# A change to a kernel

A Trainium2 kernel in raw Bass. Each change is traced through the code before it is run; then its result is given, and at the end why.

## The inputs

The reference program's inputs, by name, type and shape:

~~~text
L0_attn_hidden_states: float32 [2, 1024, 256]
L0_attn_Wqkv_w: float32 [4096, 256]
L0_attn_Wqkv_b: float32 [4096]
L0_attn_lambda_q1: float32 [128]
L0_attn_lambda_k1: float32 [128]
L0_attn_lambda_q2: float32 [128]
L0_attn_lambda_k2: float32 [128]
L0_attn_subln_w: float32 [256]
L0_attn_out_w: float32 [256, 2048]
L0_attn_out_b: float32 [256]
L0_ffn_W1: float32 [1024, 256]
L0_ffn_W2: float32 [256, 1024]
L0_ffn_W3: float32 [1024, 256]
L1_attn_Wq: float32 [256, 256]
L1_attn_bq: float32 [256]
L1_attn_Wk: float32 [256, 256]
L1_attn_bk: float32 [256]
L1_attn_Wv: float32 [256, 256]
L1_attn_bv: float32 [256]
L1_attn_Wo: float32 [256, 256]
L1_attn_bo: float32 [256]
L1_ffn_w12: float32 [8, 256, 256]
L1_ffn_w3: float32 [8, 256, 128]
L1_ffn_router_w: float32 [8, 256]
L1_ffn_expert_bias: float32 [8]
L1_ffn_sw1: float32 [1024, 256]
L1_ffn_sw2: float32 [1024, 256]
L1_ffn_sw3: float32 [256, 1024]
~~~

## The kernel

This version passes the check below. Parts that the changes do not touch are left out, as marked.

~~~python
from contextlib import ExitStack
import numpy as np
import concourse.bass as bass
from concourse import mybir
F32 = mybir.dt.float32
F32R = mybir.dt.float32r
BF16 = mybir.dt.bfloat16
ACT = mybir.ActivationFunctionType
ALU = mybir.AluOpType
AX = mybir.AxisListType
P = 128
B, T, HID = 2, 1024, 256
NT = T // P
KC = HID // P
HALF = 512
EPS = 1e-5
D0 = 128
GROUPS0 = 4
# ... lines 19 to 40 left out
def program(nc, d, ctx):
# ... lines 42 to 45 left out
    ps = [ctx.enter_context(nc.psum_tensor(f"ps{i}", [P, 2 * HALF], F32)) for i in range(4)]
    ring = [ps[0][:, 0:HALF], ps[0][:, HALF:], ps[1][:, 0:HALF], ps[1][:, HALF:]]
    xt_bank = [ps[2][:, 0:HALF], ps[2][:, HALF:], ps[3][:, 0:HALF], ps[3][:, HALF:]]
    X = sb("X", [P, NT, HID])
    XT_h = sb("XT_h", [P, KC, T], F32R)
# ... lines 51 to 83 left out
    with ExitStack() as s:
        O = sb("O", [P, NT, 4, E0], F32, s)
        ssq = sb("ssq", [P, 2 * STEPS0], F32, s)
        orms = sb("orms", [P, 2, STEPS0], F32, s)
        orstd = sb("orstd", [P, STEPS0], F32, s)
# ... lines 89 to 106 left out
        On = [sb(f"On{i}", [P, 2, E0], F32, s) for i in range(2)]
        OT_h = [sb(f"OT_h{i}", [P, 4, P], F32R, s) for i in range(2)]
        OT_l = [sb(f"OT_l{i}", [P, 4, P], F32R, s) for i in range(2)]
# ... lines 110 to 120 left out
    QS = sb("QS", [P, 4, T], F32R, s)
# ... lines 122 to 141 left out
    with ExitStack() as s:
        bb = sb("bb", [P, 4], F32, s)
        alibi = sb("alibi", [P, 2, T], F32, s)
        V1 = sb("V1", [P, NT, HID], F32, s)
# ... lines 146 to 182 left out
    xt_ps = sem("xt_ps")
    xt_hi = sem("xt_hi")
    xt_lo = sem("xt_lo")
# ... lines 186 to 213 left out
    or_done = sem("or_done")
    on_done = sem("on_done")
    ot_ps = sem("ot_ps")
    ot_hi = sem("ot_hi")
    ot_lo = sem("ot_lo")
# ... lines 219 to 263 left out
    nt_ps = sem("nt_ps")
    n_done = sem("n_done")
    t_ready = sem("t_ready")
    t_used = sem("t_used")
    pv1_done = sem("pv1_done")
    ots_done = [sem("ots_done0"), sem("ots_done1")]
    o_ps = sem("o_ps")
    rs1_done = sem("rs1_done")
    o1_done = sem("o1_done")
    o1t_ps = sem("o1t_ps")
    o1t_hi = sem("o1t_hi")
    o1t_lo = sem("o1t_lo")
    y1_mm = sem("y1_mm")
    def pass3(pe, out, a_h, a_l, b_h, b_l, start, stop, **kw):
        nc.tensor.matmul(out, a_h, b_h, start=start, stop=False, **kw)
        nc.tensor.matmul(out, a_h, b_l, start=False, stop=False, **kw)
        return nc.tensor.matmul(out, a_l, b_h, start=False, stop=stop, **kw)
    def tile(i, n=P):
        return slice(i * n, (i + 1) * n)
    def key_span(i):
        w = (i + 1) * P
# ... lines 285 to 290 stand in the diff
        u = [("u", i) for i in range(0 if last else UNITS0)]
        return [("t", STEPS0 - 2), *u[0:2], ("v", STEPS0 - 3), *u[2:4], ("t", STEPS0 - 1), ("v", STEPS0 - 2),
                *u[4:], ("v", STEPS0 - 1)]
    def out0(s, late):
        t = 2 * (s - NT) + 1
        if s == NT - 1:
            return [] if late else [("t", 0)]
        if not NT <= s < NT + NT // 2:
            return []
        return [("t", i) for i in (t + late,) if i < NT] + [("y", t - 1 + late)]
    def slot1(j, last):
        order = """t0 a0 uk0 t1 a1 uq0 t2 a2 zk0 t3 a3 zq0 n1 o0 uk1 t4 a4 t5 a5 uq1 v0 zk1 c0 t6 a6 zq1 n0 t7 a7
                   t8 a8 t9 a9 v1 t10 t11 a10 a11 v2 c1""".split()
        tokens = [(x.rstrip("0123456789"), int(x.lstrip("abcdefghijklmnopqrstuvwxyz"))) for x in order]
        dropped = set()
        if last and j == 3:
            dropped |= {("a", k) for k in range(PIECES1)} | {("n", 0)}
        if j % 2 == 1 or (last and j == 2):
            dropped |= {(k, h) for k in ("uk", "uq", "zk", "zq") for h in range(2)}
        if j == 0:
            dropped |= {("o", 0)}
        return [t for t in tokens if t not in dropped] + ([("end", 0)] if j == 3 else [])
    FIRST1 = [(x.rstrip("0123456789"), int(x.lstrip("abcdefghijklmnopqrstuvwxyzV"))) for x in
              """uk0 uq0 V0 zk0 V1 uk1 zq0 uq1 V2 zk1 V3 zq1 a0 V4 a1 V5 a2 V6 a3 V7 a4 a5 a6 a7 n0
                 a8 a9 a10 a11""".split()]
    def quads(eng, n, body):
        if n > 2:
            with eng.Fori(0, n - 1) as q:
                body(q, False)
        else:
            body(0, False)
        body(n - 1, True)
    def a_piece(k):
        i, a = (k, 0) if k < 4 else (4 + (k - 4) // 2, (k - 4) % 2 * HALF)
        z = min((i + 1) * P, a + HALF)
        return i, a, z, max(z, a + 2 * P)
    def t_piece(k):
        kb = k % 4 + (4 if k >= 8 else 0)
        half = 0 if k < 4 else HALF
        return kb, max(half, kb * P), half + HALF
    LN_B = 4 * NT
    UNITS_IT = UNITS0 + NT
    R_B = 20
    CONSTS = 9
    block = ctx.enter_context(nc.Block())
    @block.sync
    def _(sp):
        def load_wa(g):
# ... lines 339 to 367 left out
        with sp.Fori(0, B) as b:
            with sp.Fori(0, GROUPS0) as g:
                it = b * GROUPS0 + g
# ... lines 371 to 373 left out
                sp.nop(nofuse=True)
# ... lines 375 to 377 left out
            with sp.Fori(0, CH_F0 // QUAD) as q:
                sp.wait_ge(z_done, LN_B * b + NT)
# ... lines 380 to 383 left out
            sp.wait_ge(z_done, LN_B * b + 2 * NT)
# ... lines 385 to 392 left out
            sp.wait_ge(z_done, LN_B * b + 3 * NT)
# ... lines 394 to 402 left out
                        sp.dma_start(comb_bc[:, e], src.partition_broadcast(P)).then_inc(comb_in, 16)
                load_chunk(b, CH_F0 + c, c, d["fb"][c])
            with sp.Fori(0, CH_ROUTED // QUAD) as q:
                for j in range(QUAD):
                    e = q * QUAD + j
                    load_chunk(b, CH_F0 + CH_SHARED + e, j, d["fb"][CH_SHARED + e])
            sp.wait_ge(ln_done, LN_B * b + LN_B)
            sp.dma_start(d["out"][b].rearrange("(t p) n -> p t n", p=P), X[:]).then_inc(out_done, 16)
        sp.wait_ge(out_done, 16 * B + 1)
    @block.tensor
    def _(pe):
        def transpose_x(b, k):
            for j in range(NT // 2):
                if k == 0:
                    pe.wait_ge(const_in, CONSTS * 16)
                    pe.wait_ge(x_in, 16 * b + 16)
                    pe.wait_ge(gu_used, 2 * CHUNKS * b + 2)
                else:
                    pe.wait_ge(ln_done, LN_B * b + NT * (k - 1) + 2 * j + 2)
                for c in range(KC):
                    for r in range(2):
# ... lines 424 to 431 stand in the diff
            if u < UNITS0:
                if u >= 4:
                    pe.wait_ge(pj_dve, UNITS_IT * it + u - 3)
                w, n = tile(u // 2), tile(u % 2, HALF)
                for c in range(KC):
                    mm = pass3(pe, ring[u % 4], Wa_h[:, c, w], Wa_l[:, c, w], XT_h[:, c, n], XT_l[:, c, n],
                               c == 0, c == KC - 1)
            else:
                t, w = u - UNITS0, slice(UNITS0 // 2 * P, PROJ0)
                if t >= 2:
                    pe.wait_ge(pj_dve, UNITS_IT * it + u - 1)
                for c in range(KC):
# ... lines 444 to 455 stand in the diff
            if t == 0:
                pe.wait_ge(wo_lo, it + 2)
            pe.wait_ge(ot_lo, NT * it + t + 1)
            for c in range(4):
                mm = pass3(pe, ring[t % 2 * 2 + 1][:, 0:HID], OT_h[t % 2][:, c, :], OT_l[t % 2][:, c, :], Wo_h[:, c, :],
                           Wo_l[:, c, :], c == 0, c == 3)
            mm.then_inc(y_mm, 1)
        def attn0_group(b, g, out, last):
            it = b * GROUPS0 + g
            def project_out(s, late):
                for kind, t in out0(s, late) if out else ():
                    if kind == "t":
                        out_transpose(it - 1, t)
                    else:
                        if t >= 2:
                            pe.wait_ge(y_added, 3 * NT * b + NT * (g - 1) + t - 1)
                        out_product(it - 1, t)
            def scores(n):
                h, i = n // NT, n % NT
                if out and n == NT + NT // 2:
                    pe.wait_ge(y_added, 3 * NT * b + NT * g)
# ... lines 477 to 506 left out
                mm.then_inc(pt_ps, 1)
            for s in range(STEPS0):
                if s >= 2:
                    transpose_p(s - 2)
                if s != NT:
                    scores(s)
                for t in v_tiles(s):
                    project0(it, UNITS0 + t)
                project_out(s, 0)
                if s >= 3:
                    weigh_values(s - 3)
                if s == NT:
                    scores(s)
                project_out(s, 1)
            for kind, n in tail0(last):
                if kind == "u":
                    if n % 2 == 0 and n < 4:
                        pe.wait_ge(exp_done[n // 2], STEPS0 * it + STEPS0)
                    project0(it + 1, n)
                elif kind == "t":
                    transpose_p(n)
                else:
# ... lines 529 to 545 stand in the diff
                        w, n = tile(k * KC + kc), tile(h, HALF)
                        mm = pass3(pe, ps[2 + h][:, tile(k, HALF)], Fw_h[j][:, w], Fw_l[j][:, w],
                                   XT_h[:, kc, n], XT_l[:, kc, n], kc == 0, kc == KC - 1)
                    mm.then_inc(ready, 1)
        def down(b, c, j):
            cc = b * CHUNKS + c
            w = slice(2 * KC * P, FFN_COLS)
            for t in range(NT):
                if t % 4 == 0:
                    pe.wait_ge(h_lo, 2 * cc + t // 4 + 5)
                mm = pass3(pe, ring[t // 2][:, tile(t % 2, HID)], H_h[j % 2][:, tile(t)], H_l[j % 2][:, tile(t)],
                           Fw_h[j][:, w], Fw_l[j][:, w], False, True, skip_group_check=True)
                if t in (1, 3, 5):
                    mm.then_inc(y_bank, 1)
            mm.then_inc(down_mm, 1)
        def ffn(b, layer, c0, chunks):
            def body(q, last):
                for j in range(QUAD):
                    c = q * QUAD + (c0 + j)
                    if not (last and j == QUAD - 1):
                        gate_up(b, c + 1, (j + 1) % QUAD)
# ... lines 567 to 574 stand in the diff
                                    ident[:]).then_inc(ct_ps, 1)
            quads(pe, chunks // QUAD, body)
        def values1(b, t):
            if t == 0:
                pe.wait_ge(wv_lo, b + 1)
                wait_xt(b, 2)
            if t >= 2:
                pe.wait_ge(v1_done, NT * b + t - 1)
            for c in range(KC):
                mm = pass3(pe, ring[2 + t % 2][:, 0:HID], XT_h[:, c, tile(t)], XT_l[:, c, tile(t)], Wv_h[:, 0, c, :],
                           Wv_l[:, 0, c, :], c == 0, c == KC - 1)
            mm.then_inc(v1_mm, 1)
        def stack1(kind, p, h, it, heads_out):
            if kind == "uk":
                if h == 0:
                    pe.wait_ge(wb_lo, it + 1)
                if not (p == 0 and h == 0):
                    pe.wait_ge(uk_full, 4 * it + 2 * p + h)
                pe.wait_ge(o1_done, heads_out + 1)
            elif h == 1:
                pe.wait_ge(uq_full, 4 * it + 2 * p + 1)
            w, n = tile(p + (2 if kind == "uk" else 0)), tile(h, HALF)
            bank = ps[3][:, HALF:] if kind == "uk" else ps[3][:, 0:HALF]
            for c in range(KC):
                mm = pass3(pe, bank, Wb_h[:, c, w], Wb_l[:, c, w], XT_h[:, c, n], XT_l[:, c, n], c == 0, c == KC - 1)
            mm.then_inc(u_mm, 1)
        def score_piece(H, j, k):
            if k == 0 and j % 2 == 0:
                pe.wait_ge(ks_done, H + 3)
                pe.wait_ge(qs_done, H + 3)
# ... lines 605 to 617 left out
        def attn1_group(b, g, last):
# ... lines 619 to 651 left out
            for j in range(4):
# ... lines 653 to 655 left out
                for kind, n in slot1(j, last):
# ... lines 657 to 660 left out
                    elif kind in ("uk", "uq"):
                        stack1(kind, 1 if j == 0 else 0, n, it + (0 if j == 0 else 1), H - (1 if j == 2 and n == 0 else 0))
                        stacked += kind == "uk"
# ... lines 664 to 666 left out
                        pe.wait_ge(n_done, 2 * H + 2 - n)
                        max_rows(H + 1 - n, n)
                    elif kind == "v":
                        weigh_values(H, j, n)
                    elif kind == "o":
                        output(H - 1, pieces + stacked)
                    elif kind == "end":
                        output(H, pieces + (0 if last else 2))
        def attn1_out(b):
            pe.wait_ge(o1_done, HEADS1 * b + HEADS1 + 1)
            for j in range(NT // 2):
                for c in range(KC):
                    for r in range(2):
                        mm = nc.tensor.transpose(xt_bank[j][:, c * 2 * P + r * P:c * 2 * P + (r + 1) * P],
                                                 O1[:, 2 * j + r, tile(c)], ident[:])
                mm.then_inc(o1t_ps, 1)
            for t in range(NT):
                pe.wait_ge(o1t_lo, 4 * b + t // 2 + 1)
                for c in range(KC):
                    mm = pass3(pe, ring[t // 2][:, tile(t % 2, HID)], O1T_h[:, c, tile(t)], O1T_l[:, c, tile(t)],
                               Wv_h[:, 1, c, :], Wv_l[:, 1, c, :], c == 0, c == KC - 1)
# ... lines 688 to 695 stand in the diff
                               c == 0, c == KC - 1)
                mm.then_inc(lg_mm, 1)
            for t in range(NT):
                if t % 4 == 0:
                    pe.wait_ge(lg_copy, 2 * b + t // 4 + 1)
                mm = nc.tensor.transpose(ps[1][:, tile(t)], LG[:, tile(t)], ident[:])
            mm.then_inc(lg_t, 1)
        pe.wait_ge(pre_dve, 8)
        for q in range(4):
            n = tile(q, 2)
            nc.tensor.matmul(ring[q], hada[:], w2_h[:, n, :], start=True, stop=False)
            nc.tensor.matmul(ring[q], hada[:], w2_l[:, n, :], start=False, stop=True).then_inc(pre_pe, 1)
        with pe.Fori(0, B) as b:
            transpose_x(b, 0)
            wait_xt(b, 0)
            pe.wait_ge(w2_ready, 4)
            pe.wait_ge(pre_dve, 13)
            for u in range(UNITS0):
                project0(b * GROUPS0, u)
            attn0_group(b, 0, False, False)
            with pe.Fori(1, GROUPS0 - 1) as g:
                attn0_group(b, g, True, False)
            attn0_group(b, GROUPS0 - 1, True, True)
            attn0_out(b)
# ... lines 720 to 727 stand in the diff
                    values1(b, n)
                elif kind == "a":
                    if n == PIECES1 - 1:
                        pe.wait_ge(o_zero, b + 1)
                        pe.wait_ge(v1_done, NT * b + NT)
                    score_piece(b * HEADS1, 0, n)
                elif kind == "n":
                    pe.wait_ge(uq_full, 4 * GROUPS1 * b + 2)
                    max_rows(b * HEADS1, n)
            with pe.Fori(0, GROUPS1 - 1) as g:
                attn1_group(b, g, False)
            attn1_group(b, GROUPS1 - 1, True)
            attn1_out(b)
            transpose_x(b, 3)
            router(b)
            ffn(b, 1, CH_F0, CH_SHARED + CH_ROUTED)
    @block.scalar
    def _(act):
# ... lines 746 to 753 stand in the diff
                nc.scalar.activation(sd[:, tile(h, 4)], mv[:, tile(h, 4), 1], ACT.Sqrt, bias=eps_col[:]).then_inc(ln_sd, 1)
        def split_wa(it, i):
            if i == 0:
                act.wait_ge(wa_in, 16 * it + 16)
                q = slice(2 * D0, UNITS0 // 2 * D0)
                nc.scalar.mul(Wa_raw[:, :, q], Wa_raw[:, :, q], SCALE0).then_inc(wa_scaled, 1)
                act.wait_ge(wa_scaled, it + 1)
            part = (slice(None), i // 2, tile(i % 2, PROJ0 // 2))
            nc.scalar.copy(Wa_h[part], Wa_raw[part]).then_inc(wa_hi, 1)
        def scale_ba(it):
            act.wait_ge(ba_in, 32 * it + 32)
            nc.scalar.mul(ba[:, 2:6], ba[:, 2:6], SCALE0).then_inc(ba_scaled, 1)
            act.wait_ge(ba_scaled, it + 1)
        def take0(it, u):
            if u < UNITS0:
                act.wait_ge(pj_mm, UNITS_IT * it + u + 1)
                dst = K_h[:, u // 2, tile(u % 2, HALF)] if u < 4 else \
                    Q_h[:, (u - 4) // 4, (u - 4) // 2 % 2, tile(u % 2, HALF)]
                nc.scalar.activation(dst, ring[u % 4], ACT.Identity, bias=ba[:, u // 2:u // 2 + 1]).then_inc(pj_hi, 1)
# ... lines 773 to 783 stand in the diff
                for kind, t in out0(s, late) if out else ():
                    if kind == "t":
                        out_high(it - 1, t)
            def high(n):
                w = (n % NT + 1) * P
                act.wait_ge(pt_ps, STEPS0 * it + n + 1)
                if n >= 2:
                    act.wait_ge(pv_done, STEPS0 * it + n - 1)
                nc.scalar.copy(PT_h[n % 2][:, 0:w], ps[2][:, 0:w]).then_inc(pt_hi, 1)
            def squares(n):
                act.wait_ge(o_done, STEPS0 * it + n + 1)
                act.wait_ge(sq_done, STEPS0 * it + n + 1)
                nc.scalar.activation(sq_junk[:].unsqueeze(1), O[:, n % NT, bass.ds(g % 2 * 2 + n // NT, 1), :], ACT.Square,
                                     accum_out=ssq[:, bass.ds(g % 2 * STEPS0 + n, 1)]).then_inc(sq_done, 1)
            for s in range(STEPS0):
                if s >= 2:
                    high(s - 2)
                w = (s % NT + 1) * P
                if s == NT:
                    project_out(s, 0)
                for m, e in ((0, E1[s % 2]), (1, E2[s % 2])):
# ... lines 805 to 809 left out
                for t in v_tiles(s):
                    act.wait_ge(pj_dve, UNITS_IT * it + UNITS0 + t + 1)
                    nc.scalar.copy(V_h[:, t, :], O[:, t, bass.ds(g % 2 * 2 + 1, 1), :]).then_inc(v_hi, 1)
                if s >= 4:
                    squares(s - 4)
                if out and s == NT - 3:
                    out_root(it - 1)
                project_out(s, 1)
                if s in SPLIT_STEPS:
                    split_wa(it + 1, SPLIT_STEPS.index(s))
                if s == STEPS0 - 1:
                    scale_ba(it + 1)
            for kind, n in tail0(last):
                if kind == "u":
                    take0(it + 1, n)
                elif kind == "t":
                    high(n)
                else:
                    if n == STEPS0 - 2:
                        if out:
                            act.wait_ge(y_mm, NT * it)
                        act.wait_ge(wo_scaled, KC * it + KC)
                        nc.scalar.copy(Wo_h[:], Wo_raw[:]).then_inc(wo_hi, 1)
                    squares(n - 1)
            squares(STEPS0 - 1)
        def attn0_out(b):
# ... lines 836 to 842 stand in the diff
            nc.scalar.copy(Fw_h[j][:], Fw_raw[j % 2][:]).then_inc(fw_hi, 1)
        def ffn(b, c0, chunks, routed_from):
            def body(q, last, routed=False):
                for j in range(QUAD):
                    c = q * QUAD + (c0 + j)
                    cc = b * CHUNKS + c
                    if not (last and j == QUAD - 1):
                        ffn_split(b, c + 1, (j + 1) % QUAD)
                    act.wait_ge(down_mm, cc + 1)
                    for h in range(2):
                        act.wait_ge(gate_mm, 2 * cc + h + 1)
                        act.wait_ge(gu_used, 2 * cc + h + 1)
                        nc.scalar.activation(silu_g[h][:], ps[2 + h][:, 0:HALF], ACT.Silu).then_inc(silu_done, 1)
                        if routed:
                            act.wait_ge(hm_done, 2 * (b * EXPERTS + (c - (CH_F0 + CH_SHARED))) + h + 1)
                        else:
                            act.wait_ge(gu_used, 2 * cc + h + 3)
                        nc.scalar.copy(H_h[j % 2][:, tile(h, HALF)], Hf[j % 2][:, tile(h, HALF)]).then_inc(h_hi, 1)
            ffn_split(b, c0, 0)
            if routed_from is None:
                quads(act, chunks // QUAD, body)
            else:
                with act.Fori(0, (routed_from - c0) // QUAD) as q:
                    body(q, False)
                for q in range((routed_from - c0) // QUAD, chunks // QUAD):
                    body(q, q == chunks // QUAD - 1, True)
        def split_wb(it):
            act.wait_ge(wb_in, 16 * it + 16)
            nc.scalar.copy(Wb_h[:], Wb_raw[:]).then_inc(wb_hi, 1)
# ... lines 872 to 883 left out
        def max_rows(H, j, h):
            rows = slice(j % 2 * SLOT1 + MAX_ROW, j % 2 * SLOT1 + MAX_ROW + 2)
            act.wait_ge(nt_ps, 2 * H + h + 1)
            nc.scalar.copy(QS[rows, j, tile(h, HALF)], ps[3][rows, 0:HALF]).then_inc(n_done, 1)
        def attn1_group(b, g, last):
            it = b * GROUPS1 + g
            for j in range(4):
# ... lines 891 to 894 left out
                for kind, n in slot1(j, last):
# ... lines 896 to 906 left out
                    elif kind == "c" and n == 0:
                        act.wait_ge(pv1_done, 3 * H + 1 + 3)
                        nc.scalar.copy(OTs[:, 0:HALF], ps[2][:, 0:HALF]).then_inc(ots_done[0], 1)
        def attn1_out(b):
            for j in range(NT // 2):
                act.wait_ge(o1t_ps, 4 * b + j + 1)
                nc.scalar.copy(O1T_h[:, :, tile(j, 2 * P)],
                               xt_bank[j].rearrange("p (c n) -> p c n", c=KC)).then_inc(o1t_hi, 1)
        def router(b):
            act.wait_ge(rw_in, 16 * b + 16)
            nc.scalar.copy(Rw_h[:], Rw_raw[:]).then_inc(rw_hi, 1)
# ... lines 918 to 929 left out
        with act.Fori(0, B) as b:
            x_parts(b, 0)
            for u in range(UNITS0):
                take0(b * GROUPS0, u)
            attn0_group(b, 0, False, False)
            with act.Fori(1, GROUPS0 - 1) as g:
                attn0_group(b, g, True, False)
            attn0_group(b, GROUPS0 - 1, True, True)
            attn0_out(b)
# ... lines 939 to 942 left out
            nc.scalar.copy(Wv_h[:], Wv_raw[:]).then_inc(wv_hi, 1)
# ... lines 944 to 961 left out
    def _(dve):
        def x_parts(b, k):
            for j in range(NT // 2):
                dve.wait_ge(xt_hi, LN_B // 2 * b + 4 * k + j + 1)
                n = tile(j, 2 * P)
                nc.vector.tensor_tensor(XT_l[:, :, n], xt_bank[j].rearrange("p (c n) -> p c n", c=KC),
                                        XT_h[:, :, n].bitcast(F32), ALU.subtract).then_inc(xt_lo, 1)
        def residual(b, k, t, y):
            nc.vector.tensor_tensor(X[:, t, :], y, X[:, t, :], ALU.add).then_inc(z_done, 1)
        def stats(b, k, t):
            dve.wait_ge(z_done, LN_B * b + NT * k + t + 1)
            nc.vector.bn_stats(st[:, t, :], X[:, t, :]).then_inc(ln_st, 1)
        def moments(b, k, h):
            dve.wait_ge(ln_st, LN_B * b + NT * k + 4 * h + 4)
            dve.nop(nofuse=True)
            for t in range(4 * h, 4 * h + 4):
                nc.vector.bn_aggr(mv[:, t, :], st[:, t, :]).then_inc(ln_ag, 1)
        def layernorm(b, k, h):
# ... lines 980 to 983 left out
            for t in range(4 * h, 4 * h + 4):
                nc.vector.tensor_scalar(X[:, t, :], X[:, t, :], mv[:, t, 0:1], rstd[:, t:t + 1], ALU.subtract,
                                        ALU.mult).then_inc(ln_done, 1)
# ... lines 987 to 998 left out
            layernorm(b, k, 1)
        def take0(it, u):
            h, l = (K_h, K_l) if u < 4 else (Q_h, Q_l)
            at = (slice(None), u // 2) if u < 4 else (slice(None), (u - 4) // 4, (u - 4) // 2 % 2)
            at += (tile(u % 2, HALF),)
            dve.wait_ge(pj_hi, UNITS0 * it + u + 1)
            nc.vector.scalar_tensor_tensor(out=l[at], in0=ring[u % 4], scalar=ba[:, u // 2:u // 2 + 1],
                                           in1=h[at].bitcast(F32), op0=ALU.add,
                                           op1=ALU.subtract).then_inc(pj_dve, 1)
        def out_mean(it, g):
            dve.wait_ge(sq_done, STEPS0 * it + STEPS0 + 1)
            nc.vector.tensor_scalar(orms[:, 0], ssq[:, bass.ds(g % 2 * STEPS0, STEPS0)], 1.0 / E0, EPS, ALU.mult,
                                    ALU.add).then_inc(or_var, 1)
        def out_rstd(it):
            dve.wait_ge(or_act, it + 1)
            nc.vector.reciprocal(orstd[:], orms[:, 1]).then_inc(or_done, 1)
            dve.wait_ge(or_done, it + 1)
        def out_normalise(it, g, t):
            if t >= 2:
                dve.wait_ge(ot_ps, NT * it + t - 1)
            for h in range(2):
# ... lines 1020 to 1028 stand in the diff
            def project_out(s, late):
                for kind, t in out0(s, late) if out else ():
                    if kind == "t":
                        out_low(it - 1, t)
                        if 1 <= t < NT - 1:
                            out_normalise(it - 1, g + 1, t + 1)
                    else:
                        dve.wait_ge(y_mm, NT * (it - 1) + t + 1)
                        nc.vector.tensor_tensor(X[:, t, :], ring[t % 2 * 2 + 1][:, 0:HID], X[:, t, :],
                                                ALU.add).then_inc(y_added, 1)
            def mix(n):
                dve.wait_ge(exp_done[1], STEPS0 * it + n + 1)
                nc.vector.reciprocal(rsum[:, n % 8, :], lsum[:, n % 4, :]).then_inc(rsum_ready, 1)
                dve.wait_ge(rsum_ready, STEPS0 * it + n + 1)
                nc.vector.scalar_tensor_tensor(out=mixc[:, n % 4:n % 4 + 1], in0=rsum[:, n % 8, 1:2],
                                               scalar=lsum[:, n % 4, 0:1], in1=neglam[:], op0=ALU.mult,
                                               op1=ALU.mult).then_inc(mix_ready, 1)
            def low(n):
                w = (n % NT + 1) * P
                dve.wait_ge(pt_hi, STEPS0 * it + n + 1)
                nc.vector.tensor_tensor(PT_l[n % 2][:, 0:w], ps[2][:, 0:w], PT_h[n % 2][:, 0:w].bitcast(F32),
                                        ALU.subtract).then_inc(pt_lo, 1)
            def output(n):
                dve.wait_ge(pv_done, STEPS0 * it + n + 1)
                nc.vector.tensor_scalar(O[:, n % NT, bass.ds(g % 2 * 2 + n // NT, 1), :],
                                        ps[3][:, 0:E0].unsqueeze(1), rsum[:, n % 8, 0:1], None,
                                        ALU.mult).then_inc(o_done, 1)
            for s in range(STEPS0):
                if s >= 1:
                    mix(s - 1)
                if out and s == NT - 2:
                    dve.wait_ge(xb_done, 2 * b + 1)
                    out_rstd(it - 1)
                    for t in range(2):
                        out_normalise(it - 1, g + 1, t)
# ... lines 1064 to 1070 left out
                    nc.vector.tensor_reduce(nmax[:, s % 4, m:m + 1], ps[m][:, 0:(s % NT + 1) * P], AX.X, ALU.max,
                                            negate=True).then_inc(nmax_ready[m], 1)
                for t in v_tiles(s):
                    dve.wait_ge(pj_mm, UNITS_IT * it + UNITS0 + t + 1)
                    nc.vector.tensor_tensor(O[:, t, bass.ds(g % 2 * 2 + 1, 1), :], v_bank(t).unsqueeze(1),
                                            bva[:].unsqueeze(1), ALU.add).then_inc(pj_dve, 1)
                if s != NT:
                    project_out(s, 0)
                    if s >= 3:
                        output(s - 3)
                if out and s == NT // 2:
                    out_mean(it - 1, g + 1)
                project_out(s, 1)
            mix(STEPS0 - 1)
            for kind, n in tail0(last):
                if kind == "u":
                    take0(it + 1, n)
                elif kind == "t":
                    low(n)
                else:
                    output(n)
        def attn0_out(b):
# ... lines 1093 to 1106 stand in the diff
            if not routed:
                if layer == 1:
                    dve.wait_ge(ct_copy, b + 1)
                for p in ps[0:2]:
                    last = nc.vector.memset(p[:], 0.0)
                last.then_inc(y_zero, 1)
            with dve.Fori(0, chunks // QUAD) as q:
                for j in range(QUAD):
                    c = q * QUAD + (c0 + j)
                    cc = b * CHUNKS + c
                    for h in range(2):
                        n = tile(h, HALF)
                        dve.wait_ge(h_lo, 2 * cc + h + 1)
                        dve.wait_ge(silu_done, 2 * cc + h + 1)
                        dve.wait_ge(up_mm, 2 * cc + h + 1)
                        nc.vector.tensor_tensor(Hf[j % 2][:, n], ps[2 + h][:, HALF:], silu_g[h][:],
                                                ALU.mult).then_inc(gu_used, 1)
                        if routed:
                            dve.wait_ge(gu_used, 2 * cc + h + 3)
                            dve.wait_ge(comb_in, EXPERTS * 16 * b + EXPERTS * 16)
                            nc.vector.tensor_tensor(Hf[j % 2][:, n], Hf[j % 2][:, n],
                                                    comb_bc[:, bass.ds(q * QUAD + j, 1), tile(h, 4)]
                                                    .rearrange("p e t n -> p (e t n)"), ALU.mult).then_inc(hm_done, 1)
# ... lines 1130 to 1136 left out
        def stack1(kind, p, h, it):
            done, n = 4 * it + 2 * p + h, tile(h, HALF)
            if kind == "uk":
# ... lines 1140 to 1144 left out
            elif kind == "zq":
                dve.wait_ge(uq_neg, done + 1)
                for r in range(2):
                    rows = tile(r, SLOT1)
                    ins = nc.vector.tensor_tensor(QS[rows, 2 * p + r, n], st_q[rows, :], neg_q[rows, :].bitcast(F32), ALU.add)
                ins.then_inc(qs_done, 1)
# ... lines 1151 to 1169 left out
        def attn1_group(b, g, last):
            it = b * GROUPS1 + g
            def output(H, j):
# ... lines 1173 to 1176 left out
                nc.vector.tensor_tensor(O1[:, :, bass.ds(g * 4 * D1 + j * D1, D1)], o[:, :, 0:D1],
                                        rsum1[:].unsqueeze(2).to_broadcast([P, NT, D1]), ALU.mult).then_inc(o1_done, 1)
            for j in range(4):
                H = it * 4 + j
                for kind, n in slot1(j, last):
                    if kind == "a":
                        row_max(H + 1, n)
                    elif kind in ("uk", "zq"):
# ... lines 1185 to 1192 left out
        def attn1_out(b):
            for j in range(NT // 2):
                dve.wait_ge(o1t_hi, 4 * b + j + 1)
                n = tile(j, 2 * P)
                nc.vector.tensor_tensor(O1T_l[:, :, n], xt_bank[j].rearrange("p (c n) -> p c n", c=KC),
# ... lines 1198 to 1201 left out
        def router(b):
# ... lines 1203 to 1207 left out
            def then(ins):
                done[0] += 1
                ins.then_inc(rt_dve, 1)
# ... lines 1211 to 1215 left out
            def pick_first_best(vals, tmp, dst):
                then(nc.vector.tensor_reduce(tm[:], vals, AX.X, ALU.max))
                then(nc.vector.tensor_tensor(tmp, vals, over_e(tm), ALU.is_equal))
                then(nc.vector.tensor_tensor(tmp, tmp, over_t(first), ALU.mult))
# ... lines 1220 to 1225 left out
            then(nc.vector.scalar_tensor_tensor(out=sel[:], in0=oh, scalar=-1e30, in1=sel[:], op0=ALU.mult,
# ... lines 1227 to 1229 left out
            then(nc.vector.tensor_tensor(sc[:], sc[:], oh, ALU.mult))
# ... lines 1231 to 1233 left out
            then(nc.vector.tensor_tensor(comb, sc[:], over_e(tm), ALU.mult))
# ... lines 1235 to 1253 left out
        for k in range(2):
            nc.vector.tensor_tensor_reduce(out=lam_prod[:, k, :], in0=lam_in[:, 2 * k, :], in1=lam_in[:, 2 * k + 1, :],
                                           scale=1.0, scalar=0.0, op0=ALU.mult, op1=ALU.add,
                                           accum_out=lam_sum[:, k:k + 1]).then_inc(pre_dve, 1)
        nc.vector.tensor_scalar(subln[:], subln[:], 1.0 - LAMBDA_INIT, None, ALU.mult)
# ... lines 1259 to 1262 left out
        with dve.Fori(0, B) as b:
            x_parts(b, 0)
            for u in range(UNITS0):
                take0(b * GROUPS0, u)
            dve.wait_ge(w2_out, 16)
            attn0_group(b, 0, False, False)
            with dve.Fori(1, GROUPS0 - 1) as g:
                attn0_group(b, g, True, False)
            attn0_group(b, GROUPS0 - 1, True, True)
            attn0_out(b)
# ... lines 1273 to 1277 left out
            for kind, n in FIRST1:
                if kind in ("uk", "zq"):
                    stack1(kind, 0, n, b * GROUPS1)
                elif kind == "V":
                    dve.wait_ge(v1_mm, NT * b + n + 1)
                    nc.vector.tensor_tensor(V1[:, n, :], ring[2 + n % 2][:, 0:HID], rows_bc[:, 2, :],
# ... lines 1284 to 1298 left out
    def _(pool):
# ... lines 1300 to 1305 left out
        def attn0_group(b, g):
            it = b * GROUPS0 + g
            for n in range(STEPS0):
                for t in v_tiles(n):
                    pool.wait_ge(v_hi, NT * it + t + 1)
                    low(V_l[:, t, :].unsqueeze(1), O[:, t, bass.ds(g % 2 * 2 + 1, 1), :],
                        V_h[:, t, :].unsqueeze(1)).then_inc(v_lo, 1)
                w = (n % NT + 1) * P
                e1, e2 = E1[n % 2][:, 0:w], E2[n % 2][:, 0:w]
                pool.wait_ge(mix_ready, STEPS0 * it + n + 1)
                pool.nop(nofuse=True)
                nc.gpsimd.tensor_scalar(e2, e2, mixc[:, n % 4:n % 4 + 1], 1.0, ALU.mult,
                                        ALU.mult).then_inc(mix_scaled, 1)
                pool.wait_ge(mix_scaled, STEPS0 * it + n + 1)
                nc.gpsimd.tensor_tensor(e1, e1, e2, ALU.add).then_inc(p_ready, 1)
                if n in SPLIT_STEPS:
                    split_wa(it + 1, SPLIT_STEPS.index(n))
            pool.wait_ge(wo_in, 16 * it + 16)
            pool.nop(nofuse=True)
            for c in range(KC):
                w = Wo_raw[:].rearrange("p (h c) n -> p c h n", c=KC)[:, c]
# ... lines 1327 to 1332 stand in the diff
        def ffn(b, c0, chunks):
            def split(c, j):
                pool.wait_ge(fw_hi, b * CHUNKS + c + 1)
                low(Fw_l[j][:], Fw_raw[j % 2][:], Fw_h[j][:]).then_inc(fw_lo, 1)
            def body(q, last):
                for j in range(QUAD):
                    c = q * QUAD + (c0 + j)
                    if not (last and j == QUAD - 1):
                        split(c + 1, (j + 1) % QUAD)
                    for h in range(2):
                        n = tile(h, HALF)
                        pool.wait_ge(h_hi, 2 * (b * CHUNKS + c) + h + 1)
                        low(H_l[j % 2][:, n], Hf[j % 2][:, n], H_h[j % 2][:, n]).then_inc(h_lo, 1)
                    if c0 == 0 and c < len(fills):
                        nc.gpsimd.memset(*fills[c]).then_inc(qs_zero, 1)
            fills = [(QS[:, j].bitcast(F32), 0.0) for j in range(4)] + [(nmax1_cols[:].bitcast(F32), 0.0), (Vs[:], 1.0)]
            split(c0, 0)
            quads(pool, chunks // QUAD, body)
        def split_wb(it):
            pool.wait_ge(wb_hi, it + 1)
            low(Wb_l[:], Wb_raw[:], Wb_h[:]).then_inc(wb_lo, 1)
# ... lines 1354 to 1356 left out
        def head_values(j, col):
            pool.nop(nofuse=True)
            nc.gpsimd.tensor_copy(Vs[:, :, j, 0:D1], V1[:, :, bass.ds(col, D1)]).then_inc(vs_done, 1)
# ... lines 1360 to 1366 left out
                        stack1(1 if j == 0 else 0, n, it + (0 if j == 0 else 1))
                pool.wait_ge(pv1_done, 3 * (it * 4 + j) + 3 + 3)
                head_values(j, (g + 1) * 4 * D1 + j * D1)
        pool.sem_inc(fw_lo, 2)
        pool.sem_inc(h_lo, 4)
        pool.sem_inc(gu_used, 2)
        pool.sem_inc(down_mm, 2)
        for free in (a_used, t_used):
            pool.sem_inc(free, 2)
        pool.sem_inc(pv1_done, 3)
        for free in (ks_done, qs_done, *ots_done, o1_done):
            pool.sem_inc(free, 1)
        pool.sem_inc(out_done, 1)
        for free in (sq_done, wo_lo):
            pool.sem_inc(free, 1)
        for i in range(4):
            split_wa(0, i)
        with pool.Fori(0, B) as b:
            pool.wait_ge(const_in, CONSTS * 16)
            pool.wait_ge(x_in, 16 * b + 16)
            pool.wait_ge(out_done, 16 * b + 1)
# ... lines 1388 to 1393 stand in the diff
            split_wb(b * GROUPS1)
            for h in range(2):
                stack1(0, h, b * GROUPS1)
            pool.wait_ge(qs_zero, 6 * b + 6)
            pool.wait_ge(v1_done, NT * b + NT)
            for j in range(4):
                head_values(j, j * D1)
            with pool.Fori(0, GROUPS1 - 1) as g:
                attn1_group(b, g)
            for h in range(2):
                stack1(1, h, b * GROUPS1 + (GROUPS1 - 1))
            pool.wait_ge(xt_ps, LN_B // 2 * b + 12)
            add_bias(X, 1)
            pool.wait_ge(rw_in, 16 * b + 16)
            pool.wait_ge(rw_hi, b + 1)
            low(Rw_l[:], Rw_raw[:], Rw_h[:]).then_inc(rw_lo, 1)
            ffn(b, CH_F0, CH_SHARED + CH_ROUTED)
def kernel(**inputs):
    import concourse.bacc as bacc
    from concourse.bass_utils import run_bass_kernel_spmd
    f32 = np.float32
# ... lines 1415 to 1418 left out
    nq, nk = 2 * HEADS0 * D0, 2 * GROUPS0 * D0
    wa, ba, bva = [], [], []
    for g in [*range(GROUPS0), 0]:
# ... lines 1422 to 1467 left out
    arrays = {
# ... lines 1469 to 1472 left out
        "wo0": rows(a["L0_attn_out_w"]).reshape(P, GROUPS0, 4, HID).transpose(1, 0, 2, 3),
# ... lines 1474 to 1493 left out
~~~

## The check

Each version is built for the chip and then run in the instruction-level simulator with its race detector on. The run must end, and the outputs must be finite and agree with the reference within bounds. A version can fail by a data race, a semaphore race, a deadlock, NaN or inf, wrong values, a read of memory that it has not written, or a refusal by the build. The simulator fills memory that was never written with NaN and refuses most reads of bytes that still belong to an earlier tile.

## Change 1, to the kernel above

~~~diff
--- before.py
+++ after.py
@@ -285,6 +285,8 @@
         return [(a, min(max(w, a + 2 * P), a + HALF)) for a in range(0, w, HALF)]
     def v_tiles(s):
         return (2 * s, 2 * s + 1) if s < 2 else (s + 2,) if s + 2 < NT else ()
+    def out_bank(t, alone):
+        return ps[2 if alone and t % 2 else 3][:, HALF:]
     def v_bank(t):
         return ps[3 - t % 2][:, HALF:HALF + E0]
     def tail0(last):
@@ -424,8 +426,8 @@
                         mm = nc.tensor.transpose(xt_bank[j][:, c * 2 * P + r * P:c * 2 * P + (r + 1) * P],
                                                  (X if k else Xn)[:, 2 * j + r, tile(c)], ident[:])
                 mm.then_inc(xt_ps, 1)
-        def wait_xt(b, k):
-            pe.wait_ge(xt_lo, LN_B // 2 * b + 4 * k + 4)
+        def wait_xt(b, k, h=1):
+            pe.wait_ge(xt_lo, LN_B // 2 * b + 4 * k + 2 * h + 2)
         def project0(it, u):
             if u == 0:
                 pe.wait_ge(wa_lo, 4 * it + 4)
@@ -444,12 +446,12 @@
                     mm = pass3(pe, v_bank(t), XT_h[:, c, tile(t)], XT_l[:, c, tile(t)],
                                Wa_h[:, c, w], Wa_l[:, c, w], c == 0, c == KC - 1)
             mm.then_inc(pj_mm, 1)
-        def out_transpose(it, t):
+        def out_transpose(it, t, alone=False):
             pe.wait_ge(on_done, NT * it + t + 1)
-            if t >= 1:
-                pe.wait_ge(ot_lo, NT * it + t)
+            if t >= (2 if alone else 1):
+                pe.wait_ge(ot_lo, NT * it + t - (1 if alone else 0))
             for c in range(4):
-                mm = nc.tensor.transpose(ps[3][:, HALF + c * P:HALF + (c + 1) * P], On[t % 2][:, c // 2, tile(c % 2)],
+                mm = nc.tensor.transpose(out_bank(t, alone)[:, tile(c)], On[t % 2][:, c // 2, tile(c % 2)],
                                          ident[:])
             mm.then_inc(ot_ps, 1)
         def out_product(it, t):
@@ -529,17 +531,19 @@
                     weigh_values(n)
         def attn0_out(b):
             it = b * GROUPS0 + GROUPS0 - 1
-            out_transpose(it, 0)
+            out_transpose(it, 0, True)
             for t in range(NT):
                 if t + 1 < NT:
-                    out_transpose(it, t + 1)
+                    out_transpose(it, t + 1, True)
                 if t >= 2:
                     pe.wait_ge(z_done, LN_B * b + t - 1)
                 out_product(it, t)
-        def gate_up(b, c, j):
+        def gate_up(b, c, j, layer=None):
             cc = b * CHUNKS + c
             pe.wait_ge(fw_lo, cc + 3)
             for h in range(2):
+                if layer is not None:
+                    wait_xt(b, 2 * layer + 1, h)
                 pe.wait_ge(gu_used, 2 * cc + h + 1)
                 for k, ready in ((0, gate_mm), (1, up_mm)):
                     for kc in range(KC):
@@ -567,8 +571,7 @@
                     if j == 0:
                         pe.wait_ge(y_zero, 2 * b + layer + 1)
                     down(b, c, j)
-            wait_xt(b, 2 * layer + 1)
-            gate_up(b, c0, 0)
+            gate_up(b, c0, 0, layer)
             if layer == 1:
                 pe.wait_ge(rt_dve, R_B * b + R_B)
                 nc.tensor.transpose(ps[0][:, 0:P], comb_oh[:].rearrange("p a t e -> p (a t e)"),
@@ -688,8 +691,8 @@
                 mm.then_inc(y1_mm, 1)
         def router(b):
             pe.wait_ge(rw_lo, b + 1)
-            wait_xt(b, 3)
             for h in range(2):
+                wait_xt(b, 3, h)
                 for c in range(KC):
                     n = tile(h, HALF)
                     mm = pass3(pe, ps[0][:, n], Rw_h[:, c, :], Rw_l[:, c, :], XT_h[:, c, n], XT_l[:, c, n],
@@ -720,8 +723,9 @@
             transpose_x(b, 1)
             ffn(b, 0, 0, CH_F0)
             transpose_x(b, 2)
-            wait_xt(b, 2)
             for kind, n in FIRST1:
+                if n < 2 and kind[0] == "u":
+                    wait_xt(b, 2, n)
                 if kind in ("uk", "uq"):
                     stack1(kind, 0, n, b * GROUPS1, b * HEADS1)
                 elif kind == "V":
@@ -746,8 +750,7 @@
         def x_parts(b, k):
             for j in range(NT // 2):
                 act.wait_ge(xt_ps, LN_B // 2 * b + 4 * k + j + 1)
-                nc.scalar.activation(XT_h[:, :, tile(j, 2 * P)], xt_bank[j].rearrange("p (c n) -> p c n", c=KC),
-                                     ACT.Copy).then_inc(xt_hi, 1)
+                nc.scalar.copy(XT_h[:, :, tile(j, 2 * P)], xt_bank[j].rearrange("p (c n) -> p c n", c=KC)).then_inc(xt_hi, 1)
         def ln_sqrt(b, k):
             for h in range(2):
                 act.wait_ge(ln_ag, LN_B * b + NT * k + 4 * h + 4)
@@ -773,11 +776,11 @@
         def out_root(it):
             act.wait_ge(or_var, it + 1)
             nc.scalar.activation(orms[:, 1], orms[:, 0], ACT.Sqrt).then_inc(or_act, 1)
-        def out_high(it, t):
+        def out_high(it, t, alone=False):
             if t >= 2:
                 act.wait_ge(y_mm, NT * it + t - 1)
             act.wait_ge(ot_ps, NT * it + t + 1)
-            nc.scalar.copy(OT_h[t % 2][:], ps[3][:, HALF:].rearrange("p (c n) -> p c n", c=4)).then_inc(ot_hi, 1)
+            nc.scalar.copy(OT_h[t % 2][:], out_bank(t, alone).rearrange("p (c n) -> p c n", c=4)).then_inc(ot_hi, 1)
         def attn0_group(b, g, out, last):
             it = b * GROUPS0 + g
             def project_out(s, late):
@@ -836,7 +839,7 @@
             it = b * GROUPS0 + GROUPS0 - 1
             out_root(it)
             for t in range(NT):
-                out_high(it, t)
+                out_high(it, t, True)
         def ffn_split(b, c, j):
             cc = b * CHUNKS + c
             act.wait_ge(fw_in[j % 2], b * (CHUNKS * 16) + (c + (2 - j % 2)) * 16)
@@ -1020,9 +1023,9 @@
                 ins = nc.vector.tensor_scalar(On[t % 2][:, h:h + 1, :], O[:, t, bass.ds(g % 2 * 2 + h, 1), :],
                                               orstd[:, h * NT + t:h * NT + t + 1], None, ALU.mult)
             ins.then_inc(on_done, 1)
-        def out_low(it, t):
+        def out_low(it, t, alone=False):
             dve.wait_ge(ot_hi, NT * it + t + 1)
-            nc.vector.tensor_tensor(OT_l[t % 2][:], ps[3][:, HALF:].rearrange("p (c n) -> p c n", c=4),
+            nc.vector.tensor_tensor(OT_l[t % 2][:], out_bank(t, alone).rearrange("p (c n) -> p c n", c=4),
                                     OT_h[t % 2][:].bitcast(F32), ALU.subtract).then_inc(ot_lo, 1)
         def attn0_group(b, g, out, last):
             it = b * GROUPS0 + g
@@ -1093,14 +1096,10 @@
             it, g = b * GROUPS0 + GROUPS0 - 1, GROUPS0 - 1
             out_mean(it, g)
             out_rstd(it)
-            for t in range(2):
-                out_normalise(it, g, t)
-            out_low(it, 0)
+            out_low(it, 0, True)
             def next_tile(t):
                 if t + 1 < NT:
-                    out_low(it, t + 1)
-                if t + 2 < NT:
-                    out_normalise(it, g, t + 2)
+                    out_low(it, t + 1, True)
                 dve.wait_ge(y_mm, NT * it + t + 1)
             add_norm(b, 0, next_tile, lambda t: ring[t % 2 * 2 + 1][:, 0:HID])
         def ffn(b, layer, c0, chunks, routed):
@@ -1327,6 +1326,18 @@
                 nc.gpsimd.tensor_scalar(w, w, subln[:, c:c + 1], 1.0, ALU.mult, ALU.mult).then_inc(wo_scaled, 1)
             pool.wait_ge(wo_hi, it + 1)
             low(Wo_l[:], Wo_raw[:], Wo_h[:]).then_inc(wo_lo, 1)
+        def attn0_out(b):
+            it, g = b * GROUPS0 + GROUPS0 - 1, GROUPS0 - 1
+            pool.wait_ge(or_done, it + 1)
+            pool.nop(nofuse=True)
+            for t in range(NT):
+                if t >= 2:
+                    pool.wait_ge(ot_ps, NT * it + t - 1)
+                    pool.nop(nofuse=True)
+                for h in range(2):
+                    ins = nc.gpsimd.tensor_scalar(On[t % 2][:, h, :], O[:, t, g % 2 * 2 + h, :],
+                                                  orstd[:, h * NT + t:h * NT + t + 1], 1.0, ALU.mult, ALU.mult)
+                ins.then_inc(on_done, 1)
         def add_bias(src, row):
             nc.gpsimd.tensor_tensor(X[:], src[:], rows_bc[:, row, :].unsqueeze(1).to_broadcast([P, NT, HID]),
                                     ALU.add).then_inc(xb_done, 1)
@@ -1388,6 +1399,7 @@
             add_bias(Xn, 0)
             with pool.Fori(0, GROUPS0) as g:
                 attn0_group(b, g)
+            attn0_out(b)
             ffn(b, 0, CH_F0)
             pool.wait_ge(wv_hi, b + 1)
             low(Wv_l[:], Wv_raw[:], Wv_h[:]).then_inc(wv_lo, 1)
~~~

### Trace

1. Hunks in order:
   - `out_bank`: even tiles, or not alone, give `ps[3][:, HALF:]`; odd tiles when alone give `ps[2][:, HALF:]`.
   - `wait_xt` gains `h`, target `16*b + 4*k + 2*h + 2`.
   - PE `out_transpose` gets `alone`, the new bank and a looser `ot_lo` wait.
   - PE `attn0_out` passes True.
   - `gate_up` and `ffn`: the full wait becomes one per half.
   - `router`: wait per half.
   - FIRST1 loop: the full `wait_xt(b, 2)` becomes `wait_xt(b, 2, n)` before the u tokens with n < 2.
   - ACT `x_parts`: activation Copy becomes `copy`.
   - ACT `out_high` and DVE `out_low`: `alone`.
   - DVE `attn0_out`: loses its normalisations.
   - Pool `attn0_out`: new, writes `On`, reads `O` and `orstd`, waits `or_done` and `ot_ps`, increments `on_done`; called before `ffn`.

2. Does the two-bank transpose in `attn0_out` overwrite an unread tile? For t=0 and t=1 there is no `ot_lo` wait. `ps[2][:, HALF:]` last held P of step 15, read by `high` and `low`; PE's last `weigh_values` consumes the PT pair built from it, though the wait inside it stands in lines left out. Independently, PE waits `on_done` 8*it+1, which Pool raises only after `or_done`. DVE issues that reciprocal after waiting `sq_done` 16*it+17, and those squares need `o_done` and so `pv_done` of step 15, which weighs the P built from that bank. `ps[3][:, HALF:]` last held tile 7 of it-1, whose product waited `ot_lo` 8*(it-1)+8. Both are free.

3. Middle and last trips: t=2 waits `ot_lo` 8*it+1, so tile 0 has left `ps[3]`; t=3 waits 8*it+2, so tile 1 has left `ps[2]`; t=7 waits 8*it+6, tile 5. `OT_h[t % 2]` is held by `y_mm` 8*it+t-1, the product of t-2. ACT and DVE read the same `out_bank` under the same flag. `OT_l` follows `ot_hi`. After the loop, `transpose_x(b, 1)` comes behind `out_product(7)`, which waited `ot_lo` 8*it+8, so both banks are read out.

4. Pool's new work. Operands: `On[t % 2][:, h, :]` is [P, E0] in SBUF, `O[:, t, 2+h, :]` the same for g=3, and the scalar is [P, 1]. No PSUM is touched, and the form with `1.0, ALU.mult, ALU.mult` has the shape used on `e2`. Is `orstd` written? For it=3, `out_rstd(3)` brings `or_done` to 4, and Pool waits it+1 = 4. `O` was complete before `out_mean`, through `sq_done`. Every value that Pool reads has a writer ordered ahead of it.

5. Can Pool write `On[0]` while PE still transposes tile 6 of it-1? DVE ran `out_low(it-1, 7)` earlier, behind `ot_hi`, behind `ot_ps` 8*(it-1)+8. The later `or_done` carries that to Pool. For t=2, `ot_ps` 8*it+1 frees `On[0]`; for t=7, 8*it+6 frees `On[1]`. Only the second of two head instructions increments; each Q7 core takes its own share of the stream in order and completion needs all eight, so it covers both.

6. `on_done` now has two incrementing engines. DVE's last is 8*it, and it is waited by PE, returns through `ot_ps` and `ot_hi` to DVE, and precedes `or_done`. In the next batch DVE's first increment follows its `out_low(it, 7)`, behind all of Pool's. No wait can be met by a mixture.

7. Deadlock? Pool waits for `or_done`, which, of the steps in `attn0_out`, needs those of DVE and ACT only. `wo_lo` for this group was raised at the end of Pool's `attn0_group`, before `attn0_out`. PE tile 0 needs Pool's t=0, which waits for nothing from the FFN. The chain goes round. Reuse of O's space after `z_done` 8 is safe, since residual 7 depends on all eight Pool increments; earlier loads stand in lines left out.

8. `gate_up` per half, k=1. h=0 waits `xt_lo` 4+2=6 past 16*b: parts 0 and 1, columns 0 to 511, which is what `XT_h[:, kc, n]` reads. It writes `ps[2]`, both banks, which are `xt_bank[0]` and `xt_bank[1]`, exactly the parts waited for. h=1 waits 8 and writes `ps[3]`, banks 2 and 3. Data and banks agree. With layer 1, k=3 works out alike at 14 and 16.

9. `router`: h=0 waits 14, reads columns 0 to 511 and writes `ps[0][:, 0:HALF]`; h=1 waits 16 and writes the other half. Was `ps[0]` free? `transpose_x(b, 3)` waited `ln_done` up to 32*b+24 for j=3, beyond all the residuals of k=2. `ps[0]` is not an `xt_bank`. That is clean.

10. FIRST1. Order: `uk0 uq0 V0 ...`. For uk0, n=0, PE waits `xt_lo` 16*b + 8 + 2 = 16*b+10: parts 0 and 1 lowered. The columns read, `tile(0, HALF)`, are ready. Which bank is written? `bank = ps[3][:, HALF:] if kind == "uk" else ps[3][:, 0:HALF]`. That is `xt_bank[3]` for uk0 and `xt_bank[2]` for uq0. Unlike in `gate_up`, the destination is not the bank of the parts waited for. Parts 2 and 3 are read there by ACT into `XT_h` and then by DVE in `nc.vector.tensor_tensor(XT_l[:, :, n], xt_bank[j]...`, which raise `xt_lo` to 11 and 12.

11. Does another wait in `stack1` cover it? For p=0, h=0: `wb_lo` it+1, no `uk_full` because `not (p == 0 and h == 0)` is false, and `o1_done` b*HEADS1+1, which for b=0 is Pool's initial increment. `wb_lo` is Pool's `low` after `wb_hi`, an ACT copy of the weights. Its place relative to ACT's `x_parts(b, 2)` is in lines left out, but even if it comes after, it covers only ACT's reads. DVE's subtract of parts 2 and 3 is signalled by `xt_lo` alone, and nothing printed makes `wb_hi` or `wb_lo` wait for it. uq0 with h=0 has no wait in its branch. The full `wait_xt(b, 2)` inside `values1(b, 0)` comes with V0, after both writes.

12. Concretely for b=0: PE transposes j=3 into `ps[3][:, HALF:]`, sees `xt_lo` 10, and issues uk0 into the same bank while DVE's part 3 read, `xt_lo` 12, is not ordered before it. That is a write against a read, and a possible PSUM collision; the Trainium skill's PSUM page asks for guarding by bank and quadrant and says that hardware does not arbitrate.

13. The `copy` in `x_parts` computes the same plain copy into F32R. Nothing follows from it.

14. Weighing: the Pool move, the two-bank transposes, `gate_up` and `router` hold. The FIRST1 hunk leaves uk0 and uq0 writing `xt_bank[3]` and `xt_bank[2]` without order against DVE's reads. Corrupted XT or a stall might follow, but the unordered access is met first. The forecast is a data race report on `ps[3]` at the start of layer 1 in batch 0.

Verdict before the run: it fails with a data race (chance of passing: 4 in 100).

### Result

The version failed with a data race.

~~~text
PsumBankConflict: PSUM bank conflict (core 0): Activation READ(ps3) and the earlier PE WRITE(ps3) both use PSUM bank 7, partitions 0-31, and nothing orders them: the earlier instruction is PE instruction #3290 and engine Activation is only synchronized with PE instructions through #3288.
Prior Instruction I-4032 :  PE Matmult out=[dt.float32@ps3_set+512:[[1024, 128], [1, 512]]] in=[dt.float32r@XT_l_set:[[2048, 128], [1, 512]], dt.float32r@Wb_h_set+256:[[1024, 128], [1, 128]]] start_tensor_calc=False stop_tensor_calc=False tile_size=(128, 128) tile_position=(0, 0) 
Current Instruction I-7743 : ACT TensorCopy wait:S[xt_ps]>=R[Activation_tmp_7740] out=[dt.float32r@XT_h_set+768:[[2048, 128], [1024, 2], [1, 256]]] in=[dt.float32@ps3_set+512:[[1024, 128], [1, 512]]]  update:S[xt_hi]++1
~~~

## Trying a fix

Steps 10 to 12 found this. PE #3290 writes uk0 into `ps3_set+512`, `xt_bank[3]`, before ACT's part 3 read into `XT_h_set+768`. `wait_xt(b, 2, n)` is at fault: uk0 and uq0 need parts 2 and 3 read out, so the full wait must precede both.

~~~diff
--- before.py
+++ after.py
@@ -724,7 +724,6 @@
             ffn(b, 0, 0, CH_F0)
             transpose_x(b, 2)
+            wait_xt(b, 2)
             for kind, n in FIRST1:
-                if n < 2 and kind[0] == "u":
-                    wait_xt(b, 2, n)
                 if kind in ("uk", "uq"):
                     stack1(kind, 0, n, b * GROUPS1, b * HEADS1)
~~~

The wait for `xt_lo` 16*b+12 follows DVE's part 3 subtract, itself behind ACT's copy, so uk0 and uq0 find both banks read out. The per-half waits in `gate_up` and `router` stay, since their columns and banks match. No count changes and no cycle arises: `x_parts` needs only the transposes already issued. The remaining risk is a fault in left-out lines, or in Pool's new normalisation, though the first run reached layer 1 past it. Chance of passing: 92 in 100.

The patched version passed the check.

The run confirms that the full wait ahead of `FIRST1` ends the reported conflict and that the rest of change 1 passes beside it; no hunk was tested alone, and the patched version was not run on a chip. The patch cures the fault. It gives up the early start of uk0 and uq0 on half the columns. uq0's bank alone would need only 16*b+11, but uk0 comes first in `FIRST1`.

## Why change 1 failed

The rule is the one in the message and in the Trainium skill's PSUM page: two engines' accesses to one bank and quadrant must be ordered, and the chip does not arbitrate. Ready operands do not make a destination free. In the passing kernel the full wait ahead of the whole `FIRST1` loop protected both banks.

The fault is also one for a chip (not run): ACT could copy uk0's product of `Wb` and `XT` into `XT_h` as X transposed, or the two accesses could collide.

The trace in hindsight. The forecast was right. Step 10 decided it, by comparing uk0's destination with the parts that 16*b+10 covers.

Steps 11, 12 and 14 put the weight on DVE's subtract, while the reported pair has ACT's part 3 copy. Step 10 had named both readers. The message settles step 11's doubt: neither `wb_lo` nor anything else ordered ACT's read before uk0.

The uq0 race on `xt_bank[2]` was not reported; the same restored wait removes it. Steps 2, 7 and 11 leaned partly on left-out lines. The patched version keeps the Pool normalisation, the two-bank transposes and the half waits of `gate_up` and `router`, so the check accepts them together.

To carry over. When a full wait is split into per-part waits, check both sides of every instruction that now stands behind only a weaker wait: the data it reads, and whether the memory it writes, here a PSUM bank, still holds a part that the weaker target does not cover and no other order protects.
